# A change to a kernel

A Trainium2 kernel in raw Bass. Each change is traced through the code before it is run; then its result is given, and at the end why.

## The inputs

From the reference program:

~~~python
kernel_name = 'mk_gnn_preln_d2_gnn_r8_7b52c6'
~~~

The reference program's inputs, by name, type and shape:

~~~text
x: float32 [6250, 128]
src: int32 [100000]
dst: int32 [100000]
edge_attr_128: float32 [100000, 128]
L0_gnn_W1_nbr: float32 [128, 128]
L0_gnn_W1_root: float32 [128, 128]
L0_gnn_b1: float32 [128]
L0_gnn_W2_nbr: float32 [128, 128]
L0_gnn_W2_root: float32 [128, 128]
L0_gnn_b2: float32 [128]
L1_gnn_W: float32 [256, 384]
L1_gnn_b: float32 [256]
L1_gnn_gamma: float32 [256]
L1_gnn_beta: float32 [256]
~~~

## The kernel

This version passes the check below. Parts that the changes do not touch are left out, as marked.

~~~python
import concourse.bass as bass
from concourse import mybir
from contextlib import ExitStack
def build_gnn(nc, x, src_cols, dst_cols, src_rows, dst_rows, edge_t, w1n, w1r, w2n, w2r, b1, b2,
              wab, wc, lb, gamma_beta, out, edges):
    F32, BF16, I32, I16 = mybir.dt.float32, mybir.dt.bfloat16, mybir.dt.int32, mybir.dt.int16
    ALU = mybir.AluOpType
    ACT = mybir.ActivationFunctionType
    AX = mybir.AxisListType
    ds = bass.ds
    P = 128
    NP, F = x.shape
    NT = NP // P
    NB = 7
    NI = NT // NB
    GT = 4
    GE = GT * P
    NG = edge_t.shape[0]
    TILES = NG * GT
    E = edges
    SL = 4
    ITER = NG // SL
    H2 = 2 * F
# ... lines 24 to 33 stand in the diff
        def sb(name, shape, dt=F32):
            return ctx.enter_context(nc.sbuf_tensor(name, shape, dt))
        def dram(name, shape, dt=F32):
            return nc.dram_tensor(name, shape, dt).ap()
        def sem(name):
            return ctx.enter_context(nc.semaphore(name))
        h_tab = [dram("h0_tab", (NP, F)), dram("h1_tab", (NP, F))]
        p_tab = dram("p_tab", (NP, H2))
        z_tab = dram("z_tab", (NG, P, 2 * GE))
# ... lines 43 to 46 left out
        X = sb("X", [P, NT, F])
        H = sb("H", [P, NT, F])
        Q = sb("Q", [P, 3, NT, H2], BF16)
# ... lines 50 to 55 left out
        WAB = sb("WAB", [P, 2 * H2])
        WC = sb("WC", [P, H2])
        B1, B2 = sb("B1", [P, F]), sb("B2", [P, F])
        LB = sb("LB", [P, 2])
        GB = sb("GB", [P, 4])
        iota_i = sb("iota_i", [P, F], I32)
        iota = sb("iota", [P, F])
        upper = sb("upper", [P, F])
# ... lines 64 to 66 left out
        wneg = sb("wneg", [P, NT])
        wpos = sb("wpos", [P, NT])
        words = sb("words", [1, NG], I32)
        words2 = sb("words2", [1, NG], I32)
        inv_deg = sb("inv_deg", [P, NT])
        ones = sb("ones", [P, P])
        ones_bf = sb("ones_bf", [P, P], BF16)
        bn = sb("bn", [P, 24])
        ARENA = 11776
        arena = sb("arena", [P, ARENA])
        q_space = Q[:].rearrange("p a b c -> p (a b c)").bitcast(F32)
        def carve(space, at, *shape, dt=F32):
            n = 1
            for d in shape:
                n *= d
            w = n if dt in (F32, I32) else n // 2
            assert at + w <= space.shape[1], (at, w)
            v = space[:, at:at + w]
            if dt != F32:
                v = v.bitcast(dt)
            if len(shape) == 2:
                v = v.rearrange("p (a b) -> p a b", a=shape[0])
            elif len(shape) == 3:
                v = v.rearrange("p (a b c) -> p a b c", a=shape[0], b=shape[1])
            return v, at + w
        AGG, _ = carve(arena, 0, NT, F + 1)
# ... lines 93 to 107 left out
        group_at, a = carve(q_space, a, NG)
        rows, a = carve(q_space, a, SL * GT, F)
        onehot, a = carve(q_space, a, 2, GE)
        hs, a = carve(q_space, a, F)
        hst, a = carve(q_space, a, F)
        winhot, a = carve(q_space, a, WT, NT, dt=BF16)
        ranked, a = carve(q_space, a, WT * NT)
        rank, a = carve(q_space, a, WT)
        hist, a = carve(q_space, a, TILES)
# ... lines 117 to 135 stand in the diff
            return PS[:, ds(bank, 1), cols].rearrange("p a f -> p (a f)")
        def banks(n):
            return PS[:, n:n + 2, :].rearrange("p a b -> p (a b)")[:, 0:NB * F]
        def bc(ap, n):
            return ap.unsqueeze(2).to_broadcast([ap.shape[0], ap.shape[1], n])
        def rep(ap, n):
# ... lines 142 to 147 stand in the diff
            k.source, k.h_ready, k.stored = sem(f"{name}_source"), sem(f"{name}_h_ready"), sem(f"{name}_stored")
        def norm_sems(k, name):
            k.centred, k.squared = sem(f"{name}_centred"), sem(f"{name}_squared")
            k.squares_used = sem(f"{name}_squares_used")
            k.var, k.root = sem(f"{name}_var"), sem(f"{name}_root")
        in_idx, in_x, in_w = sem("in_idx"), ring("in_x", NI), sem("in_w")
# ... lines 154 to 166 left out
        for c in range(2):
            k = Sems()
            k.onehot_ready, k.sum_ready = sem(f"conv{c}_onehot_ready"), sem(f"conv{c}_sum_ready")
            k.sum_added = sem(f"conv{c}_sum_added")
# ... lines 171 to 184 left out
        pq.turned, pq.evicted, pq.product = sem("pq_turned"), sem("pq_evicted"), sem("pq_product")
        pq.p_ready, pq.p_stored = sem("pq_p_ready"), ring("pq_p_stored", 2)
        pq.part, pq.rest = ring("pq_part", 3), ring("pq_rest", 2)
        srt = Sems()
        srt.win_ready, srt.winhot_ready = sem("sort_win_ready"), sem("sort_winhot_ready")
        srt.hist_ready, srt.hist_taken = sem("sort_hist_ready"), sem("sort_hist_taken")
        srt.total_ready, srt.hist_turned = sem("sort_total_ready"), sem("sort_hist_turned")
        srt.hist_t_ready, srt.base_summed, srt.base_ready = (
            sem("sort_hist_t_ready"), sem("sort_base_summed"), sem("sort_base_ready"))
        srt.base_stored, srt.base_in = sem("sort_base_stored"), sem("sort_base_in")
        srt.passed_ready, srt.words_summed = sem("sort_passed_ready"), sem("sort_words_summed")
        srt.words_ready = sem("sort_words_ready")
        srt.ranked, srt.pos_ready = sem("sort_ranked"), sem("sort_pos_ready")
        p1 = Sems()
        p1.oht_ready, p1.oht_used, p1.z_ready = sem("pass1_oht_ready"), sem("pass1_oht_used"), sem("pass1_z_ready")
        p1.done, p1.stats_done = sem("pass1_done"), sem("pass1_stats_done")
        p1.edges_landed, p1.z_stored = ring("pass1_edges_landed", SL), ring("pass1_z_stored", SL)
        norm = Sems()
# ... lines 203 to 215 stand in the diff
        def stepper(eng, s, base=0):
            n = [0]
            def step(ins):
                n[0] += 1
                ins.then_inc(s, 1)
                eng.wait_ge(s, base + n[0])
            step.n = n
            return step
        def windows(eng, g, words=words):
            word = nc.values_load(words[0:1, ds(g, 1)], engines=(eng.engine,), min_val=0,
                                  max_val=64 * (NT - 1) + NT - 1,
                                  skip_runtime_bounds_check_because="src and dst lie in the padded nodes")
            return eng.snap(word // 64), eng.snap(word % 64 + 1)
        def window(w):
            return nc.s_assert_within(w, 0, NT - 1,
                                      skip_runtime_bounds_check_because="src and dst lie in the padded nodes")
        def tick(eng, reg):
            eng.reg_add(reg, reg, 1)
            return eng.snap(reg, min_val=1, max_val=NG * NT)
        def in_turn(eng, lag, body):
            lead = max(1, -(-lag // SL))
            for i in range(lead):
                for s in range(SL):
                    body(i, s)
            with eng.Fori(lead, ITER) as i:
                for s in range(SL):
# ... lines 242 to 247 stand in the diff
            if isinstance(i, int) and not 0 <= i < ITER:
                return None
            return i, s
        def rows_of(tab, i):
            return tab[ds(i * (NB * P), NB * P), :].rearrange("(j p) f -> p j f", p=P)
        def sorted_rows(g):
            return m_tab[ds(g * GE, GE), :].rearrange("(t p) f -> p t f", p=P)
        def columns(tab, g):
            return tab[:, ds(g * GT, GT)]
# ... lines 257 to 280 left out
        def _(sp):
# ... lines 282 to 316 left out
            def load_edges(g, s):
                sp.dma_start(ebuf[:, s, :], square(edge_t, g)).then_inc(p1.edges_landed[s], 16)
                sp.dma_start(d16[:, s, :], row16(dst16_tab, g)).then_inc(p1.edges_landed[s], 16)
# ... lines 320 to 323 left out
            def edges_in_z_out(i, s):
                g = i * SL + s
                if not (isinstance(i, int) and i == ITER - 1):
                    sp.wait_ge(p1.done, g + SL + 1)
                    load_edges(g + SL, s)
                sp.wait_ge(p1.z_ready, g + SL + 1)
                sp.dma_start(square(z_tab, g), zb[:, s, :]).then_inc(p1.z_stored[s], 16)
            with sp.Fori(0, ITER - 1) as i:
                for s in range(SL):
                    edges_in_z_out(i, s)
            for s in range(SL):
                edges_in_z_out(ITER - 1, s)
# ... lines 336 to 355 stand in the diff
                             ).then_inc(fin.out[i % 3], 16)
            all_stored(sp, fin.out)
        @block.gpsimd
        def _(pool):
            nc.gpsimd.iota(iota_i[:], pattern=[[1, F]], base=0, channel_multiplier=0).then_inc(iota_done, 1)
            nc.gpsimd.iota(win_i[:, 0, :], pattern=[[-P, NT]], base=0, channel_multiplier=0).then_inc(iota_done, 1)
            nc.gpsimd.iota(win_i[:, 1, :], pattern=[[P, NT]], base=0, channel_multiplier=1).then_inc(iota_done, 1)
            nc.gpsimd.iota(group_at_i, pattern=[[GE, NG]], base=0, channel_multiplier=0).then_inc(iota_done, 1)
            nc.gpsimd.memset(ones[:], 1.0)
            nc.gpsimd.memset(ones_bf[:], 1.0)
            nc.gpsimd.memset(AGG, 0.0).then_inc(agg_zeroed, 1)
            def gather_all(n, table, buf, width, freed, before):
                for g in range(NG):
                    s = g % SL
                    if g >= SL:
                        pool.wait_ge(freed, before + g - SL + 1)
                        pool.sem_inc(wait_done, 1)
# ... lines 373 to 379 left out
            gather_all(0, h_tab[0], rows, F, conv[0].group_done, 0)
            pool.wait_ge(node[0].h_ready, NI)
            nc.gpsimd.memset(AGG, 0.0).then_inc(agg_zeroed, 1)
            pool.wait_ge(node[0].stored, 16 * NI)
            gather_all(1, h_tab[1], rows, F, conv[1].group_done, 0)
            all_stored(pool, pq.p_stored)
# ... lines 386 to 404 stand in the diff
                for i in range(NI):
                    act.wait_ge(k.centred, i + 1)
                    if i >= 2:
                        act.wait_ge(k.squares_used, i - 1)
# ... lines 409 to 412 left out
            for c in range(2):
# ... lines 414 to 419 left out
                if c == 0:
                    act.sem_inc(srt.hist_taken, 1)
                with act.Fori(0, ITER) as i:
                    act.wait_ge(n.root_turned, i + 1)
                    act.sem_inc(wait_done, 1)
# ... lines 425 to 463 left out
            def evict(i, s):
                g = i * SL + s
                act.wait_ge(p1.done, g + SL + 1)
                if not (isinstance(i, int) and i == 0):
                    act.wait_ge(p1.z_stored[s], i * 16)
                    act.wait_ge(p1.stats_done, g - SL + 1)
                for h in range(2):
                    ins = nc.scalar.activation(zb[:, s, h * GE:(h + 1) * GE], PS[:, 2 * s + h, :], ACT.Identity,
                                               bias=LB[:, h:h + 1])
                ins.then_inc(p1.z_ready, 1)
            all_stored(act, pq.p_stored)
            act.wait_ge(pq.part[2], CH)
            act.sem_inc(p1.z_ready, SL)
# ... lines 477 to 511 stand in the diff
            step = stepper(dve, chain)
            dve.wait_ge(iota_done, 4)
            step(v.tensor_copy(iota[:], iota_i[:]))
            step(v.tensor_copy(wneg[:], win_i[:, 0, :]))
            step(v.tensor_copy(wpos[:], win_i[:, 1, :]))
            step(v.tensor_scalar(ident[:], iota[:], wpos[:, 0:1], None, ALU.is_equal))
            step(v.tensor_copy(group_at, group_at_i))
            step(v.tensor_scalar(upper[:], iota[:], wpos[:, 0:1], None, ALU.is_gt))
            v.tensor_copy(upper_bf[:], upper[:]).then_inc(consts, 1)
# ... lines 521 to 528 left out
            def layer_norm(k, out_ready):
                step(v.tensor_scalar(stat[:, 1, :], stat[:, 0, :], -1.0 / F, None, ALU.mult))
                for i in range(NI + 1):
                    if i < NI:
                        t = slice(i * NB, (i + 1) * NB)
                        v.tensor_tensor(H[:, t, :], X[:, t, :], bc(stat[:, 1, t], F), ALU.add).then_inc(k.centred, 1)
# ... lines 535 to 560 left out
            def add_sums(k, n, w):
# ... lines 562 to 565 left out
                v.tensor_tensor(a, a, pair_sums((n + 1) % 2, cols), ALU.add).then_inc(k.sum_added, 1)
            def sum_by_window(k, g, pair, before):
                lo, hi = windows(dve, g)
                with dve.Fori(lo, hi) as w:
                    n, w = tick(dve, pair), window(w)
                    v.scalar_tensor_tensor(onehot[:, ds(n % 2, 1), :].rearrange("p a (t b) -> p (a t) b", b=P),
                                           bc(dst_f[:, ds(g * GT, GT)], P), wneg[:, ds(w, 1)],
                                           rep(iota[:], GT), ALU.add, ALU.is_equal).then_inc(k.onehot_ready, 1)
# ... lines 574 to 578 left out
            def place_by_rank(i):
                dve.wait_ge(srt.ranked, i + 1)
                at = dve.snap(i * 3)
                v.tensor_tensor(ranked.rearrange("p (h b) -> p h b", h=2), PS[:, 4:6, 0:WT * NT // 2],
                                winhot.rearrange("p (h a) b -> p h (a b)", h=2), ALU.mult).then_inc(srt_step, 1)
                dve.wait_ge(srt_step, at + 1)
                v.tensor_reduce(rank, ranked.rearrange("p (a b) -> p a b", b=NT), AX.X, ALU.add).then_inc(srt_step, 1)
                dve.wait_ge(srt_step, at + 2)
                v.tensor_copy(pos_i[:, ds(i * WT, WT)], rank).then_inc(srt_step, 1)
                dve.wait_ge(srt_step, at + 3)
# ... lines 589 to 608 stand in the diff
            dve.wait_ge(words_in, 16)
            dve.wait_ge(floats_ready, 1)
            step(v.tensor_scalar(pos_i[:], src_i[:], 7, None, ALU.logical_shift_right))
            v.tensor_copy(src_win, pos_i[:]).then_inc(srt.win_ready, 1)
            dve.wait_ge(srt.win_ready, 1)
            for c in range(2):
                k, n = conv[c], node[c]
                dve.wait_ge(agg_zeroed, c + 1)
                dve.sem_inc(k.sum_added, 1)
                pair, before = dve.alloc_register(f"dve_pair{c}"), dve.alloc_register(f"dve_before{c}")
                dve.reg_mov(pair, 0)
                dve.reg_mov(before, 0)
                v.memset(PS[:, 0, 0:F + 1], 0.0).then_inc(k.sum_ready, 1)
# ... lines 622 to 673 left out
            def onehot_by_window(i, s, pair):
                lo, hi = windows(dve, i * SL + s)
# ... lines 676 to 681 left out
            def count_z(g, s, valid=GE):
                dve.wait_ge(p1.z_ready, g + SL + 1)
                for h in range(2):
                    ins = v.bn_stats(stats[:, h, ds(g, 1), :].rearrange("p a b -> p (a b)"),
                                     zb[:, s, h * GE:h * GE + valid])
                ins.then_inc(p1.stats_done, 1)
            dve.wait_ge(pq.part[2], CH)
            all_stored(dve, pq.p_stored)
            pair = dve.alloc_register("dve_pair2")
            dve.reg_mov(pair, 0)
            def pass1(i, s):
                if back(i, s, 0):
                    onehot_by_window(i, s, pair)
                at = back(i, s, 1)
# ... lines 696 to 698 left out
                if s == SL - 1 and not (isinstance(i, int) and i == ITER):
                    x = X[:, ds(i, 1), :].rearrange("p a f -> p (a f)")
                    v.tensor_tensor(x, x, H[:, ds(i, 1), :].rearrange("p a f -> p (a f)"), ALU.add)
            in_turn(dve, 1, pass1)
            dve.wait_ge(p1.stats_done, NG)
            nst = stepper(dve, norm.step)
            for h in range(2):
                nst(v.bn_aggr(bn[:, 2 * h:2 * h + 2], stats[:, h].rearrange("p a b -> p (a b)")))
            mv = bn[:, 0:4].rearrange("p (h k) -> p k h", k=2)
            v.tensor_scalar(bn[:, 4:6], mv[:, 1, :], EPS, None, ALU.add).then_inc(norm.var, 1)
            dve.wait_ge(norm.root, 1)
# ... lines 710 to 773 stand in the diff
                    dve.wait_ge(fin.out[i % 3], 16 * (i // 3))
                v.tensor_tensor(outs[:, i % 3, :], banks(4 + i % 2 * 2), node_tiles(X, i), ALU.add
                                ).then_inc(fin.added, 1)
        @block.tensor
        def _(pe):
            mm, turn = nc.tensor.matmul, nc.tensor.transpose
# ... lines 780 to 785 left out
            for c in range(2):
                k, n = conv[c], node[c]
                pair = pe.alloc_register(f"pe_pair{c}")
                pe.reg_mov(pair, 0)
                wn, wr, b = (W1N, W1R, B1) if c == 0 else (W2N, W2R, B2)
                pe.sem_inc(n.root_turned, 1)
                if c == 1:
                    pe.wait_ge(srt.total_ready, 1)
# ... lines 794 to 811 stand in the diff
                       ).then_inc(srt.words_summed, 1)
                with pe.Fori(0, ITER) as i:
                    for s in range(SL):
                        lo, hi = windows(pe, i * SL + s)
                        pe.wait_ge(rows_landed[s], i * (16 * GT) + 16 * GT * (c * ITER + 1))
                        with pe.Fori(lo, hi):
                            m = tick(pe, pair)
                            pe.wait_ge(k.onehot_ready, m)
                            pe.wait_ge(k.sum_added, m)
                            hot = onehot[:, ds(m % 2, 1), :].rearrange("p a e -> p (a e)")
                            for t in range(GT):
                                ins = mm(pair_sums(m % 2, slice(0, F)), rows[:, s * GT + t, :],
                                         hot[:, t * P:(t + 1) * P], start=t == 0, stop=t == GT - 1,
                                         skip_group_check=True)
                            high = hot.bitcast(BF16).rearrange("p (e k) -> p e k", k=2)
                            for t in range(GT if c == 0 else 0):
                                ins = mm(pair_sums(m % 2, slice(F, F + 1)),
                                         high[:, t * P:(t + 1) * P, 1:2].rearrange("p e k -> p (e k)"),
                                         ones_bf[:, 0:1], start=t == 0, stop=t == GT - 1, skip_group_check=True)
                            ins.then_inc(k.sum_ready, 1)
                        mm(PS[:, 7, 0:1], ones_bf[:], ones_bf[:, 0:1], start=True, stop=True).then_inc(k.group_done, 1)
                        if s == 1:
                            pe.wait_ge(srt.winhot_ready, i + (1 + c * ITER))
                            if c == 0:
                                for t in range(WT):
                                    ins = mm(PS[0:NT, 5, t:t + 1], winhot[:, t, :], ones_bf[:, 0:1],
                                             start=True, stop=True)
                                ins.then_inc(srt.hist_ready, 1)
                            else:
                                pe.wait_ge(srt.base_in, i * 16 + 16)
                                for h in range(2):
# ... lines 843 to 845 left out
                                    ins = mm(PS[:, 4 + h, 0:cols], ones[0:1, :], brow[0:1, h * cols:(h + 1) * cols],
# ... lines 847 to 851 left out
                        elif s == 2:
                            pe.wait_ge(n.root_lhs, i + 1)
                            mm(PS[:, 3, 0:F], hst, wr[:], start=True, stop=False)
                            ins = mm(PS[:, 3, 0:F], ones[0:1, :], b[0:1, :], start=False, stop=c == 0)
# ... lines 856 to 871 left out
            def turn_h(i):
# ... lines 873 to 875 left out
                for j in range(NB):
                    ins = turn(place(0, j), H[:, i * NB + j, :], ident[:])
                ins.then_inc(pq.turned, 1)
            turn_h(0)
            for c in range(CH):
# ... lines 881 to 886 left out
                for j in range(j0, j1):
                    bank = PS[:, 2 + 3 * (c % 2) + j - j0, :]
                    ins = mm(bank, ht[:, i % 2, j * F:(j + 1) * F], WAB[:], start=True, stop=True)
# ... lines 890 to 893 left out
            pair = pe.alloc_register("pe_pair2")
            pe.reg_mov(pair, 0)
            with pe.Fori(0, ITER) as i:
                for s in range(SL):
                    g = i * SL + s
                    lo, hi = windows(pe, g)
                    pe.wait_ge(p1.edges_landed[s], i * 32 + 32)
                    pe.wait_ge(p1.z_ready, g + 1)
                    for h in range(2):
                        mm(PS[:, 2 * s + h, :], WC[:, h * F:(h + 1) * F], ebuf[:, s, :], start=True, stop=False,
                           skip_group_check=True)
                    with pe.Fori(lo, hi) as w:
                        m, w = tick(pe, pair), window(w)
                        pe.wait_ge(p1.oht_ready, m)
                        hot = oht[:, ds(m % 2, 1), :].rearrange("p a e -> p (a e)")
                        for h in range(2):
                            for j in range(3):
                                part = Q[:, j, ds(w, 1), h * F:(h + 1) * F].rearrange("p a b -> p (a b)")
                                ins = mm(PS[:, 2 * s + h, :], part, hot, start=False, stop=False,
                                         skip_group_check=True)
                        ins.then_inc(p1.oht_used, 1)
                    pe.wait_ge(rows_landed[s], i * (16 * GT) + 16 * GT * (2 * ITER + 1))
                    for t in range(GT):
                        for h in range(2):
                            ins = mm(PS[:, 2 * s + h, t * P:(t + 1) * P],
# ... lines 919 to 949 stand in the diff
                    pe.wait_ge(fin.added, i - 1)
                for j in range(NB):
                    ins = turn(place(4 + i % 2 * 2, j), MSUM[:, i * NB + j, :], ident[:])
                ins.then_inc(fin.turned, 1)
def kernel(x, src, dst, edge_attr_128, L0_gnn_W1_nbr, L0_gnn_W1_root, L0_gnn_b1, L0_gnn_W2_nbr,
# ... lines 955 to 959 left out
    P, GE = 128, 512
    N, F = x.shape
    E = src.shape[0]
    NP = -(-N // P) * P
    NG = -(-E // GE)
# ... lines 965 to 970 left out
    sp, dp = padded(src, EP, N), padded(dst, EP, N)
# ... lines 972 to 991 left out
~~~

## The check

Each version is built for the chip and then run in the instruction-level simulator with its race detector on. The run must end, and the outputs must be finite and agree with the reference within bounds. A version can fail by a data race, a semaphore race, a deadlock, NaN or inf, wrong values, a read of memory that it has not written, or a refusal by the build. The simulator fills memory that was never written with NaN and refuses most reads of bytes that still belong to an earlier tile. The race detector takes semaphore waits and drains, with what follows from them, as order. Queue order serves between TensorE's matmuls and transposes, except in the row-tile case below; on another engine it does not order a compute instruction's write after an earlier compute instruction's read, whatever the distance. It also counts as data races, when nothing orders them, two engines on one PSUM bank and 32-partition quadrant, reads included; two matmuls from different row tiles of one tiling mode into one bank and quadrant; and two Pool instructions in which different Q7 cores both read or both write the same 16 partitions, the cores being counted from each operand's start partition. A wait on an engine's compute instruction covers its earlier compute instructions. Most reads of SBUF or PSUM bytes last written under another tensor's name are refused, padding included.

## Change 1, to the kernel above

~~~diff
--- before.py
+++ after.py
@@ -24,10 +24,24 @@
     MW = F + 4
     WT = 16
     KB = 112
+    BATCH = [(0, 4), (4, 7)]
+    NBT = len(BATCH)
+    BG = KB // GT
+    FIRST = (BATCH[0][1] - BATCH[0][0]) * BG
+    RZ = 8
+    DITER = NG // RZ
+    MR = 7
+    PER = 2 * MR
+    MID = 15
+    MIDS = FIRST // PER
+    OFF = [0, 2, 4, 6, 7, 9, 11, 13, PER]
+    LAST = NG - FIRST
+    SD = 4
     EPS = 1e-5
     SUBS = [(0, 3), (3, 5), (5, 7)]
     CH = len(SUBS) * NI
     assert NI * NB == NT and ITER * SL == NG and NG % 4 == 0 and NT == ITER
+    assert FIRST % PER == 0 and LAST % MR == 0 and MID * RZ >= FIRST + RZ and MID + MIDS < DITER
     HALF = NG // 2
     ctx = ExitStack()
     with ctx:
@@ -117,19 +131,19 @@
         brow, a = carve(q_space, a, WT * NT)
         hist_t, a = carve(q_space, a, TILES // KB * NT)
         base_s, a = carve(q_space, a, TILES // KB * NT)
-        total, a = carve(q_space, a, 4)
-        total_rep, a = carve(q_space, a, KB)
+        total, a = carve(q_space, a, 4, NBT)
+        total_rep, a = carve(q_space, a, NBT, KB)
         passed, a = carve(q_space, a, 2, NG)
         stat, a = carve(q_space, a, 6, NT)
         o_s, a = carve(q_space, a, 2, NB * F)
         src_win = stats[:].rearrange("p a b c -> p (a b c)")[:, 0:TILES]
-        zin, a = carve(q_space, 0, SL, 2 * GE)
-        soft, a = carve(q_space, a, SL, 2 * GE)
-        msg_t, a = carve(q_space, a, 2, GE)
-        mrow, a = carve(q_space, a, SL, GT, MW)
-        mrow_in, a = carve(q_space, a, SL, GT, MW)
-        shot, a = carve(q_space, a, 2, GE)
-        MSUM, _ = carve(arena, 0, NT, F)
+        zin, a = carve(q_space, 0, RZ, 2 * GE)
+        mrow, a = carve(q_space, a, RZ, GT, MW)
+        mrow_in, a = carve(q_space, a, MR, GT, MW)
+        shot, a = carve(q_space, a, SD, GE)
+        MSUM, a = carve(arena, 0, NT, F)
+        soft, a = carve(arena, a, RZ, GE)
+        msg_t, a = carve(arena, a, 2, GE)
         outs, _ = carve(q_space, 0, 3, NB * F)
         PS = ctx.enter_context(nc.psum_tensor("PS", [P, 8, 512], F32))
         def pair_sums(bank, cols):
@@ -142,6 +156,9 @@
             return ap.unsqueeze(1).to_broadcast([ap.shape[0], n, ap.shape[1]])
         class Sems:
             pass
+        class Mid:
+            def __init__(self, k):
+                self.k = k
         def ring(name, n):
             return [sem(f"{name}{k}") for k in range(n)]
         def table_sems(k, name):
@@ -203,13 +220,13 @@
         norm.step, norm.var, norm.root = sem("norm_step"), sem("norm_var"), sem("norm_root")
         norm.ready = sem("norm_ready")
         ms = Sems()
-        ms.z_in, ms.act_step, ms.dve_step = ring("msg_z_in", SL), sem("msg_act_step"), sem("msg_dve_step")
-        ms.abs_ready, ms.ln_ready, ms.gate_ready = sem("msg_abs_ready"), sem("msg_ln_ready"), sem("msg_gate_ready")
-        ms.soft_ready, ms.msg_t_ready, ms.turned = sem("msg_soft_ready"), sem("msg_t_ready"), sem("msg_turned")
+        ms.z_in, ms.act_step, ms.dve_step = ring("msg_z_in", RZ), sem("msg_act_step"), sem("msg_dve_step")
+        ms.abs_ready, ms.ln_ready, ms.soft_ready = sem("msg_abs_ready"), sem("msg_ln_ready"), sem("msg_soft_ready")
+        ms.msg_t_ready, ms.turned = sem("msg_t_ready"), sem("msg_turned")
         ms.row_ready, ms.scattered, ms.pads_zeroed = (
-            sem("msg_row_ready"), ring("msg_scattered", SL), sem("msg_pads_zeroed"))
+            sem("msg_row_ready"), ring("msg_scattered", RZ), sem("msg_pads_zeroed"))
         sg = Sems()
-        sg.row_in, sg.hot_ready, sg.sums_zeroed = ring("sum_row_in", SL), sem("sum_hot_ready"), sem("sum_zeroed")
+        sg.row_in, sg.hot_ready, sg.sums_zeroed = ring("sum_row_in", MR), sem("sum_hot_ready"), sem("sum_zeroed")
         sg.sum_ready, sg.sum_added, sg.summed = sem("sum_ready"), sem("sum_added"), sem("sum_summed")
         fin = Sems()
         fin.turned, fin.added, fin.out = sem("fin_turned"), sem("fin_added"), ring("fin_out", 3)
@@ -242,6 +259,43 @@
                     body(i, s)
             for n in range(lag):
                 body(ITER + n // SL, n % SL)
+        def in_eights(eng, lag, body):
+            for d in range(MID + 1):
+                if d in (0, MID):
+                    for s in range(RZ):
+                        body(d, s)
+                elif d == 1:
+                    with eng.Fori(1, MID) as i:
+                        for s in range(RZ):
+                            body(i, s)
+            with eng.Fori(1, MIDS - 1) as k:
+                for s in range(RZ):
+                    body(Mid(k), s)
+            for n in range((MID + MIDS - 1) * RZ, NG + lag):
+                body(n // RZ, n % RZ)
+        def back8(d, s, n):
+            m = -((s - n) // RZ)
+            s = s - n + m * RZ
+            if isinstance(d, int):
+                d -= m
+                return (d, s) if 0 <= d and d * RZ + s < NG else None
+            if isinstance(d, Mid):
+                return (Mid(d.k - m) if m else d), s
+            return (d - m if m else d), s
+        def group_of(d, s):
+            return (d.k + MID) * RZ + s if isinstance(d, Mid) else d * RZ + s
+        def eight_of(d):
+            return d.k + MID if isinstance(d, Mid) else d
+        def sorted_of(d, s):
+            if isinstance(d, int):
+                if not MID <= d < MID + MIDS:
+                    return []
+                k = d - MID
+            elif isinstance(d, Mid):
+                k = d.k
+            else:
+                return []
+            return [(k * PER + o, o % MR, k * 2 + o // MR) for o in range(OFF[s], OFF[s + 1])]
         def back(i, s, n):
             k = -((s - n) // SL)
             i, s = i - k if k else i, s - n + k * SL
@@ -336,20 +390,37 @@
             for s in range(SL):
                 sp.wait_ge(p1.z_stored[s], 16 * ITER)
             sp.wait_ge(p1.done, NG + SL)
-            with sp.Fori(0, ITER) as i:
-                for s in range(SL):
-                    g = i * SL + s
-                    sp.wait_ge(ms.soft_ready, g + 1)
+            def load_sorted(j, q):
+                sp.dma_start(mrow_in[:, q], sorted_rows(j)).then_inc(sg.row_in[q], 16)
+            def refill(d, s):
+                for j, q, u in sorted_of(d, s):
+                    if isinstance(j, int) and j == 0:
+                        for p in range(RZ):
+                            sp.wait_ge(ms.scattered[p], 16 * GT * (FIRST // RZ))
+                        for p in range(MR):
+                            load_sorted(p, p)
+                    if not (isinstance(j, int) and j + MR >= FIRST):
+                        sp.wait_ge(sg.summed, j + 1)
+                        load_sorted(j + MR, q)
+            def pass2(d, s):
+                at = back8(d, s, 0)
+                if at:
+                    g = group_of(*at)
+                    sp.wait_ge(ms.msg_t_ready, g + 1)
                     sp.dma_start(zin[:, s, :], square(z_tab, g)).then_inc(ms.z_in[s], 16)
-            for s in range(SL):
-                sp.wait_ge(ms.scattered[s], 16 * GT * ITER)
-            for s in range(SL):
-                sp.dma_start(mrow_in[:, s], sorted_rows(s)).then_inc(sg.row_in[s], 16)
-            with sp.Fori(0, ITER - 1) as i:
-                for s in range(SL):
-                    g = i * SL + s
-                    sp.wait_ge(sg.summed, g + 1)
-                    sp.dma_start(mrow_in[:, s], sorted_rows(g + SL)).then_inc(sg.row_in[s], 16)
+                at = back8(d, s, 3)
+                if at:
+                    refill(*at)
+            in_eights(sp, 3, pass2)
+            for s in range(RZ):
+                sp.wait_ge(ms.scattered[s], 16 * GT * len(range(s, NG, RZ)))
+            sp.wait_ge(sg.summed, FIRST)
+            for q in range(MR):
+                load_sorted(FIRST + q, q)
+            with sp.Fori(0, LAST // MR - 1) as t:
+                for q in range(MR):
+                    sp.wait_ge(sg.summed, t * MR + (FIRST + q + 1))
+                    load_sorted(t * MR + (FIRST + MR + q), q)
             for i in range(NI):
                 sp.wait_ge(fin.added, i + 1)
                 sp.dma_start(rows_of(out, i), outs[:, i % 3, :].rearrange("p (j f) -> p j f", f=F)
@@ -386,19 +457,18 @@
             gather_all(2, p_tab, prow, H2, p1.done, SL)
             pool.wait_ge(p1.done, NG + SL)
             nc.gpsimd.memset(mrow[:, :, :, F:MW].rearrange("p a b c -> p (a b) c"), 0.0).then_inc(ms.pads_zeroed, 1)
+            pool.wait_ge(p1.stats_done, NG)
+            for q in range(SL):
+                pool.wait_ge(p1.z_stored[q], 16 * ITER)
+            nc.gpsimd.memset(MSUM.rearrange("p a b -> p (a b)"), 0.0).then_inc(sg.sums_zeroed, 1)
             pool.wait_ge(srt.pos_ready, ITER)
             for g in range(NG):
-                s = g % SL
+                s = g % RZ
                 pool.wait_ge(ms.row_ready, g + 3)
                 for k in range(GT):
                     t = g * GT + k
                     nc.gpsimd.indirect_dma_start(m_tab, bass.IndirectOffsetOnAxis(pos_i[:, t:t + 1], 0),
                                                  mrow[:, s, k, :], None).then_inc(ms.scattered[s], 16)
-                if g == 0:
-                    pool.wait_ge(p1.stats_done, NG)
-                    for q in range(SL):
-                        pool.wait_ge(p1.z_stored[q], 16 * ITER)
-                    nc.gpsimd.memset(MSUM.rearrange("p a b -> p (a b)"), 0.0).then_inc(sg.sums_zeroed, 1)
         @block.scalar
         def _(act):
             def squares(k):
@@ -477,35 +547,53 @@
             in_turn(act, 0, evict)
             act.wait_ge(norm.var, 1)
             nc.scalar.activation(bn[:, 6:8], bn[:, 4:6], ACT.Sqrt).then_inc(norm.root, 1)
-            def softened(i, s):
-                g = i * SL + s
+            def gates(d, s):
+                act.wait_ge(ms.z_in[s], eight_of(d) * 16 + 16)
+                nc.scalar.activation(zin[:, s, 0:GE], zin[:, s, 0:GE], ACT.Sigmoid, bias=bn[:, 10:11], scale=bn[:, 8:9])
+            def size(d, s):
+                g = group_of(d, s)
+                act.wait_ge(ms.msg_t_ready, g + 1)
+                nc.scalar.activation(soft[:, s, :], zin[:, s, GE:2 * GE], ACT.Abs, bias=bn[:, 11:12], scale=bn[:, 9:10]
+                                     ).then_inc(ms.abs_ready, 1)
+            def small_power(d, s):
+                g = group_of(d, s)
                 act.wait_ge(ms.abs_ready, g + 1)
                 nc.scalar.activation(soft[:, s, :], soft[:, s, :], ACT.Exp, scale=-1.0).then_inc(ms.act_step, 1)
+            def logarithm(d, s):
+                g = group_of(d, s)
                 act.wait_ge(ms.act_step, g + 1)
                 nc.scalar.activation(soft[:, s, :], soft[:, s, :], ACT.Ln, bias=1.0).then_inc(ms.ln_ready, 1)
-            def gate(i, s):
-                g = i * SL + s
-                act.wait_ge(ms.soft_ready, g + SL + 1)
-                nc.scalar.activation(soft[:, s, 0:GE], soft[:, s, 0:GE], ACT.Exp, scale=-1.0
-                                     ).then_inc(ms.gate_ready, 1)
-            def take_rows(i, s):
-                g, q = i * SL + s, s % 2
+            def take_rows(d, s):
+                g, q = group_of(d, s), s % 2
                 act.wait_ge(ms.turned, g + 3)
-                if not (isinstance(i, int) and i == 0):
-                    act.wait_ge(ms.scattered[s], i * (16 * GT))
+                if not (isinstance(d, int) and d == 0):
+                    act.wait_ge(ms.scattered[s], eight_of(d) * (16 * GT))
                 nc.scalar.copy(mrow[:, s, :, 0:F], PS[:, 2 + q, :].rearrange("p (a b) -> p a b", b=F))
                 nc.scalar.copy(mrow[:, s, :, F:F + 1].rearrange("p a b -> p (a b)"), columns(src_f, g)
                                ).then_inc(ms.row_ready, 1)
-            def pass2(i, s):
-                for n, stage in ((0, softened), (1, gate), (3, take_rows)):
-                    at = back(i, s, n)
+            def four(d, s, stage):
+                for n in range(SL):
+                    at = back8(d, s + n, 0)
                     if at:
                         stage(*at)
-            nc.scalar.preload_act_table_set("natural_log_exp_and_others")
+            def pass2(d, s):
+                def rows(n):
+                    at = back8(d, s + n, SL)
+                    if at:
+                        take_rows(*at)
+                if s % SL == 0:
+                    four(d, s, gates)
+                    rows(0)
+                    four(d, s, size)
+                    rows(1)
+                    four(d, s, small_power)
+                    rows(2)
+                    four(d, s, logarithm)
+                    rows(3)
             act.wait_ge(norm.ready, 1)
             act.wait_ge(ms.pads_zeroed, 1)
             act.sem_inc(ms.row_ready, 2)
-            in_turn(act, 3, pass2)
+            in_eights(act, SL, pass2)
         @block.vector
         def _(dve):
             v = nc.vector
@@ -589,20 +677,27 @@
                 dve.sem_inc(srt.pos_ready, 1)
             def sort_tables():
                 dve.wait_ge(srt.hist_taken, ITER + 1)
-                step(v.tensor_reduce(total[0:NT, 0:1], hist[0:NT, :], AX.X, ALU.add))
-                v.tensor_scalar(total_rep[0:NT, :], ones[0:NT, 0:KB], total[0:NT, 0:1], None, ALU.mult
-                                ).then_inc(srt.total_ready, 1)
+                for b, (k0, k1) in enumerate(BATCH):
+                    step(v.tensor_reduce(total[0:NT, 0, b:b + 1], hist[0:NT, k0 * KB:k1 * KB], AX.X, ALU.add))
+                for b in range(NBT):
+                    ins = v.tensor_scalar(total_rep[0:NT, b, :], ones[0:NT, 0:KB], total[0:NT, 0, b:b + 1], None, ALU.mult)
+                ins.then_inc(srt.total_ready, 1)
                 dve.wait_ge(srt.hist_turned, 1)
                 v.tensor_copy(hist_t[0:KB, :], PS[0:KB, 4, 0:TILES // KB * NT]).then_inc(srt.hist_t_ready, 1)
-                step(v.tensor_copy(total[0:NT, 1:2], PS[0:NT, 6, 0:1]))
-                step(v.tensor_tensor(total[0:NT, 2:3], total[0:NT, 1:2], total[0:NT, 0:1], ALU.add))
-                step(v.tensor_scalar(total[0:NT, 3:4], total[0:NT, 1:2], 1.0 - GE, None, ALU.add))
-                step(v.tensor_scalar(passed[0:NT, 0, :], group_at[0:NT, :], total[0:NT, 2:3], 64.0, ALU.is_ge, ALU.mult))
-                step(v.tensor_scalar(passed[0:NT, 1, :], group_at[0:NT, :], total[0:NT, 3:4], None, ALU.is_ge))
+                step(v.tensor_copy(total[0:NT, 1, :], PS[0:NT, 6, 0:NBT]))
+                step(v.tensor_tensor(total[0:NT, 2, :], total[0:NT, 1, :], total[0:NT, 0, :], ALU.add))
+                step(v.tensor_scalar(total[0:NT, 3, :], total[0:NT, 1, :], 1.0 - GE, None, ALU.add))
+                for b, (k0, k1) in enumerate(BATCH):
+                    at, g = group_at[0:NT, 0:(k1 - k0) * BG], slice(k0 * BG, k1 * BG)
+                    step(v.tensor_scalar(passed[0:NT, 0, g], at, total[0:NT, 2, b:b + 1], 64.0, ALU.is_ge, ALU.mult))
+                    step(v.tensor_scalar(passed[0:NT, 1, g], at, total[0:NT, 3, b:b + 1], None, ALU.is_ge))
                 v.tensor_tensor(passed[0:NT, 0, :], passed[0:NT, 0, :], passed[0:NT, 1, :], ALU.add
                                 ).then_inc(srt.passed_ready, 1)
                 dve.wait_ge(srt.base_summed, 1)
-                v.tensor_copy(base_s[0:KB, :], PS[0:KB, 5, 0:TILES // KB * NT]).then_inc(srt.base_ready, 1)
+                for k0, k1 in BATCH:
+                    ins = v.tensor_scalar(base_s[0:KB, k0 * NT:k1 * NT], PS[0:KB, 5, k0 * NT:k1 * NT],
+                                          float(k0 * KB * P), None, ALU.add)
+                ins.then_inc(srt.base_ready, 1)
                 dve.wait_ge(srt.words_summed, 1)
                 v.tensor_scalar(words2[:], PS[0:1, 6, 0:NG], -1.0, None, ALU.add).then_inc(srt.words_ready, 1)
             dve.wait_ge(natural_stored, 32)
@@ -710,64 +805,68 @@
             inverse_root(nst, bn[:, 4:6], bn[:, 6:8], bn[:, 14:16], bn[:, 16:18])
             nst(v.tensor_tensor(bn[:, 8:10], bn[:, 14:16], GB[:, 0:2], ALU.mult))
             nst(v.tensor_tensor(bn[:, 18:20], mv[:, 0, :], bn[:, 8:10], ALU.mult))
-            nst(v.tensor_tensor(bn[:, 10:12], GB[:, 2:4], bn[:, 18:20], ALU.subtract))
-            nst(v.tensor_scalar(bn[:, 12:13], bn[:, 8:9], -1.0, None, ALU.mult))
-            v.tensor_scalar(bn[:, 13:14], bn[:, 10:11], -1.0, None, ALU.mult).then_inc(norm.ready, 1)
-            def take_z(i, s):
-                g = i * SL + s
-                dve.wait_ge(ms.z_in[s], i * 16 + 16)
-                if not (isinstance(i, int) and i == 0):
-                    dve.wait_ge(ms.gate_ready, g - SL + 1)
-                v.tensor_scalar(zin[:, s, 0:GE], zin[:, s, 0:GE], bn[:, 12:13], bn[:, 13:14], ALU.mult, ALU.add
-                                ).then_inc(ms.dve_step, 1)
-                v.tensor_scalar(zin[:, s, GE:2 * GE], zin[:, s, GE:2 * GE], bn[:, 9:10], bn[:, 11:12],
-                                ALU.mult, ALU.add).then_inc(ms.dve_step, 1)
-                dve.wait_ge(ms.dve_step, g * 2 + 2)
-                v.tensor_scalar(soft[:, s, :].bitcast(I32), zin[:, s, :].bitcast(I32), 0x7FFFFFFF, None,
-                                ALU.bitwise_and).then_inc(ms.abs_ready, 1)
-            def soften(i, s):
-                g = i * SL + s
-                dve.wait_ge(ms.ln_ready, g + 1)
-                v.scalar_tensor_tensor(soft[:, s, :], zin[:, s, :], 0.0, soft[:, s, :], ALU.max, ALU.add
-                                       ).then_inc(ms.soft_ready, 1)
-            def message(i, s):
-                g, q = i * SL + s, s % 2
-                dve.wait_ge(ms.gate_ready, g + 1)
-                dve.wait_ge(ms.turned, g + 1)
-                v.tensor_tensor(msg_t[:, q, :], soft[:, s, 0:GE], soft[:, s, GE:2 * GE], ALU.mult
-                                ).then_inc(ms.msg_t_ready, 1)
-            def pass2(i, s):
-                for n, stage in ((0, take_z), (1, soften), (2, message)):
-                    at = back(i, s, n)
-                    if at:
-                        stage(*at)
-            dve.wait_ge(norm.ready, 1)
-            dve.sem_inc(ms.soft_ready, SL)
-            in_turn(dve, 2, pass2)
-            pair, before = dve.alloc_register("dve_pair3"), dve.alloc_register("dve_before3")
+            v.tensor_tensor(bn[:, 10:12], GB[:, 2:4], bn[:, 18:20], ALU.subtract).then_inc(norm.ready, 1)
+            pair = dve.alloc_register("dve_pair3")
+            past = [dve.alloc_register(f"dve_before3_{k}") for k in range(SD - 1)]
             dve.reg_mov(pair, 0)
-            dve.reg_mov(before, 0)
+            for p in past:
+                dve.reg_mov(p, 0)
             def add_sum(n):
                 dve.wait_ge(sg.sum_ready, n)
                 dve.wait_ge(sg.sum_added, n)
-                a = MSUM[:, ds(dve.snap(before, min_val=0, max_val=NT - 1), 1), :].rearrange("p a b -> p (a b)")
-                v.tensor_tensor(a, a, pair_sums((n + 1) % 2, slice(0, F)), ALU.add).then_inc(sg.sum_added, 1)
+                at = dve.snap(past[-1], min_val=0, max_val=NT - 1)
+                a = MSUM[:, ds(at, 1), :].rearrange("p a b -> p (a b)")
+                v.tensor_tensor(a, a, PS[:, ds((n + 1) % SD + SD, 1), 0:F].rearrange("p a b -> p (a b)"), ALU.add
+                                ).then_inc(sg.sum_added, 1)
+                for k in range(SD - 2, 0, -1):
+                    dve.reg_mov(past[k], past[k - 1])
+            def sum_sorted(j, q, u):
+                lo, hi = windows(dve, j, words2)
+                dve.wait_ge(sg.row_in[q], u * 16 + 16)
+                src = mrow_in[:, q, :, F:F + 1].rearrange("p a b -> p (a b)")
+                with dve.Fori(lo, hi) as w:
+                    n, w = tick(dve, pair), window(w)
+                    v.scalar_tensor_tensor(shot[:, ds(n % SD, 1), :].rearrange("p a (t b) -> p (a t) b", b=P),
+                                           bc(src, P), wneg[:, ds(w, 1)], rep(iota[:], GT),
+                                           ALU.add, ALU.is_equal).then_inc(sg.hot_ready, 1)
+                    add_sum(n)
+                    dve.reg_mov(past[0], w)
+            def scale_z(d, s):
+                g = group_of(d, s)
+                dve.wait_ge(ms.abs_ready, g + 1)
+                v.tensor_scalar(zin[:, s, GE:2 * GE], zin[:, s, GE:2 * GE], bn[:, 9:10], bn[:, 11:12],
+                                ALU.mult, ALU.add).then_inc(ms.dve_step, 1)
+            def soften(d, s):
+                g = group_of(d, s)
+                dve.wait_ge(ms.ln_ready, g + 1)
+                dve.wait_ge(ms.dve_step, g + 1)
+                v.scalar_tensor_tensor(soft[:, s, :], zin[:, s, GE:2 * GE], 0.0, soft[:, s, :], ALU.max, ALU.add
+                                       ).then_inc(ms.soft_ready, 1)
+            def message(d, s):
+                g, q = group_of(d, s), s % 2
+                dve.wait_ge(ms.soft_ready, g + 1)
+                dve.wait_ge(ms.turned, g + 1)
+                v.tensor_tensor(msg_t[:, q, :], zin[:, s, 0:GE], soft[:, s, :], ALU.mult).then_inc(ms.msg_t_ready, 1)
+            def pass2(d, s):
+                for n, stage in ((0, scale_z), (1, soften), (2, message)):
+                    at = back8(d, s, n)
+                    if at:
+                        stage(*at)
+                if back8(d, s, 0):
+                    for j, q, u in sorted_of(d, s):
+                        sum_sorted(j, q, u)
+            dve.wait_ge(norm.ready, 1)
+            dve.sem_inc(ms.msg_t_ready, RZ)
+            for k in range(1, SD):
+                v.memset(PS[:, SD + (k + 1) % SD, 0:F], 0.0).then_inc(sg.sum_ready, 1)
             dve.wait_ge(sg.sums_zeroed, 1)
             dve.sem_inc(sg.sum_added, 1)
-            v.memset(PS[:, 0, 0:F], 0.0).then_inc(sg.sum_ready, 1)
-            with dve.Fori(0, ITER) as i:
-                for s in range(SL):
-                    lo, hi = windows(dve, i * SL + s, words2)
-                    dve.wait_ge(sg.row_in[s], i * 16 + 16)
-                    src = mrow_in[:, s, :, F:F + 1].rearrange("p a b -> p (a b)")
-                    with dve.Fori(lo, hi) as w:
-                        n, w = tick(dve, pair), window(w)
-                        v.scalar_tensor_tensor(shot[:, ds(n % 2, 1), :].rearrange("p a (t b) -> p (a t) b", b=P),
-                                               bc(src, P), wneg[:, ds(w, 1)], rep(iota[:], GT),
-                                               ALU.add, ALU.is_equal).then_inc(sg.hot_ready, 1)
-                        add_sum(n)
-                        dve.reg_mov(before, w)
-            add_sum(tick(dve, pair))
+            in_eights(dve, 2, pass2)
+            with dve.Fori(0, LAST // MR) as t:
+                for q in range(MR):
+                    sum_sorted(t * MR + (FIRST + q), q, t + 2 * MIDS)
+            for k in range(SD - 1):
+                add_sum(tick(dve, pair))
             for i in range(NI):
                 dve.wait_ge(fin.turned, i + 1)
                 if i >= 3:
@@ -794,18 +893,20 @@
                     blocks = TILES // KB
                     for blk in range(blocks):
                         turn(PS[0:KB, 4, blk * NT:(blk + 1) * NT], hist[0:NT, blk * KB:(blk + 1) * KB], ident[0:NT, 0:NT])
-                    mm(PS[0:NT, 6, 0:1], upper[0:NT, 0:NT], total[0:NT, 0:1], start=True, stop=True
+                    mm(PS[0:NT, 6, 0:NBT], upper[0:NT, 0:NT], total[0:NT, 0, :], start=True, stop=True
                        ).then_inc(srt.hist_turned, 1)
                     pe.wait_ge(srt.hist_t_ready, 1)
-                    mm(PS[0:KB, 5, 0:blocks * NT].rearrange("p (k w) -> p k w", w=NT), total_rep[0:NT, :],
-                       rep(upper[0:NT, 0:NT], blocks), start=True, stop=False, skip_group_check=True)
-                    mm(PS[0:KB, 5, 0:blocks * NT], upper[0:KB, 0:KB], hist_t[0:KB, :], start=False, stop=False,
+                    mm(PS[0:KB, 5, 0:blocks * NT], upper[0:KB, 0:KB], hist_t[0:KB, :], start=True, stop=False,
                        skip_group_check=True)
-                    for blk in range(blocks - 1):
-                        rest = blocks - 1 - blk
-                        ins = mm(PS[0:KB, 5, (blk + 1) * NT:blocks * NT].rearrange("p (k w) -> p k w", w=NT),
-                                 ones[0:KB, 0:KB], rep(hist_t[0:KB, blk * NT:(blk + 1) * NT], rest),
-                                 start=False, stop=rest == 1, skip_group_check=True)
+                    for bt, (k0, k1) in enumerate(BATCH):
+                        ins = mm(PS[0:KB, 5, k0 * NT:k1 * NT].rearrange("p (k w) -> p k w", w=NT),
+                                 total_rep[0:NT, bt, :], rep(upper[0:NT, 0:NT], k1 - k0), start=False, stop=False,
+                                 skip_group_check=True)
+                        for blk in range(k0, k1 - 1):
+                            rest = k1 - 1 - blk
+                            ins = mm(PS[0:KB, 5, (blk + 1) * NT:k1 * NT].rearrange("p (k w) -> p k w", w=NT),
+                                     ones[0:KB, 0:KB], rep(hist_t[0:KB, blk * NT:(blk + 1) * NT], rest),
+                                     start=False, stop=bt == NBT - 1 and rest == 1, skip_group_check=True)
                     ins.then_inc(srt.base_summed, 1)
                     pe.wait_ge(srt.passed_ready, 1)
                     mm(PS[0:1, 6, 0:NG], ones[0:NT, 0:1], passed[0:NT, 0, :], start=True, stop=True
@@ -919,31 +1020,42 @@
                                      prow[:, s * GT + t, h * F:(h + 1) * F], ident[:], start=False, stop=t == GT - 1,
                                      skip_group_check=True)
                     ins.then_inc(p1.done, 1)
-            def turn_msg(i, s):
-                g, q = i * SL + s, s % 2
-                pe.wait_ge(ms.msg_t_ready, g + 1)
+            pair = pe.alloc_register("pe_pair3")
+            pe.reg_mov(pair, 0)
+            def sum_sorted(j, q):
+                lo, hi = windows(pe, j, words2)
+                with pe.Fori(lo, hi):
+                    m = tick(pe, pair)
+                    pe.wait_ge(sg.hot_ready, m)
+                    pe.wait_ge(sg.sum_added, m)
+                    for t in range(GT):
+                        hot = shot[:, ds(m % SD, 1), t * P:(t + 1) * P].rearrange("p a e -> p (a e)")
+                        ins = mm(PS[:, ds(m % SD + SD, 1), 0:F].rearrange("p a b -> p (a b)"), mrow_in[:, q, t, 0:F],
+                                 hot, start=t == 0, stop=t == GT - 1)
+                    ins.then_inc(sg.sum_ready, 1)
+                mm(PS[:, 0, 0:1], ones_bf[:], ones_bf[:, 0:1], start=True, stop=True).then_inc(sg.summed, 1)
+            def turn_msg(d, s):
+                g, q = group_of(d, s), s % 2
+                pe.wait_ge(ms.msg_t_ready, g + (RZ + 1))
                 pe.wait_ge(ms.row_ready, g + 1)
                 for t in range(GT):
                     ins = turn(PS[:, 2 + q, t * P:(t + 1) * P], msg_t[:, q, t * P:(t + 1) * P], ident[:])
                 ins.then_inc(ms.turned, 1)
+            def pass2(d, s):
+                at = back8(d, s, 2)
+                if at:
+                    turn_msg(*at)
+                if back8(d, s, 0):
+                    for j, q, u in sorted_of(d, s):
+                        sum_sorted(j, q)
             pe.wait_ge(norm.ready, 1)
             pe.sem_inc(ms.turned, 2)
-            in_turn(pe, 0, turn_msg)
-            pair = pe.alloc_register("pe_pair3")
-            pe.reg_mov(pair, 0)
-            with pe.Fori(0, ITER) as i:
-                for s in range(SL):
-                    lo, hi = windows(pe, i * SL + s, words2)
-                    with pe.Fori(lo, hi):
-                        m = tick(pe, pair)
-                        pe.wait_ge(sg.hot_ready, m)
-                        pe.wait_ge(sg.sum_added, m)
-                        for t in range(GT):
-                            hot = shot[:, ds(m % 2, 1), t * P:(t + 1) * P].rearrange("p a e -> p (a e)")
-                            ins = mm(pair_sums(m % 2, slice(0, F)), mrow_in[:, s, t, 0:F], hot,
-                                     start=t == 0, stop=t == GT - 1)
-                        ins.then_inc(sg.sum_ready, 1)
-                    mm(PS[:, 7, 0:1], ones_bf[:], ones_bf[:, 0:1], start=True, stop=True).then_inc(sg.summed, 1)
+            in_eights(pe, 2, pass2)
+            with pe.Fori(0, LAST // MR) as t:
+                for q in range(MR):
+                    sum_sorted(t * MR + (FIRST + q), q)
+            for k in range(SD - 2):
+                tick(pe, pair)
             pe.wait_ge(sg.sum_added, pe.snap(tick(pe, pair) + 1))
             for i in range(NI):
                 if i >= 2:
~~~

### Trace

1. Hunks, in order.
- Constants: BATCH, FIRST, RZ, MR, SD, OFF.
- Carves: total and total_rep per batch. zin, mrow (RZ=8), mrow_in (7) and shot (4) go in q_space; soft and msg_t go in arena.
- Helpers: Mid, in_eights, back8, group_of, sorted_of.
- Semaphores: z_in and scattered grow to 8, row_in to 7; gate_ready goes.
- SP: z loads are interleaved with sorted loads of batch 1.
- Pool: the MSUM memset moves ahead of the scatters.
- ACT: Sigmoid/Abs/Exp/Ln in fours.
- DVE: per-batch sort tables, new stages, a sum pipeline of depth 4 on banks 4–7.
- PE: per-batch base sums, turns lagging by 2, interleaved sums.

2. Sizes. The seven KB blocks give TILES=784, so NG=196, ITER=NT=49, FIRST=112, LAST=84, MIDS=8, DITER=24. Asserts: 112%14=0, 84%7=0, 120>=120, 23<24. Q holds 3·49·256 bf16 = 18816 words. zin 8192 + mrow 4224 + mrow_in 3696 + shot 2048 = 18160. Arena: 6272+4096+1024 = 11392 of 11776. The first q_space chain grows by 116 words; its start is left out, and the printed part is about 9500.

3. Does in_eights cover each group once? d=0, Fori 1..14, d=15, Mid(1..6) = d 16..21, then n from 176 to 196+lag. `back8(15,0,3)` gives (14,5), and sorted_of is empty there. Mid(1) stepping back gives Mid(0), which is 15. At n=176, d=22 gives k=7. Sorted j runs 0..111, with u=j//7. At (24,4) stage 0 yields g=196 and None. ACT's fours at (24,4) skip gates and take rows 192..195. Complete.

4. Sort tables. The totals are reduced over tiles 0:448 and 448:784. Bank 6 receives `upper` times both total columns, an exclusive window prefix for each batch. In bank 5 the K=112 matmul over all 343 columns has start=True, and every later one accumulates on columns already written. The stop falls at bt=1, rest=1. base_s of batch 2 adds 4·112·128=57344, equal to FIRST·512. `passed` compares local group starts with local totals, and `group_at[0:NT, 0:(k1-k0)*BG]` has 112 and 84 entries, so the words are batch-local as required. total_ready on the last instruction covers the earlier one.

5. Does soft in arena race with pass-1 buffers? ACT first passes `act.wait_ge(ms.z_in[s], ...)`; SP issued that load after all z_stored and `p1.done, NG + SL`. norm.ready covers DVE's pass-1 reads. Closed for soft. msg_t follows through ln_ready.

6. Moved MSUM memset. It lost the row_ready wait that preceded it. It retains p1.done (PE readers), stats_done NG (DVE readers) and every z_stored. DVE waits sums_zeroed before in_eights.

7. Elementwise hazards, slot s, group g. The load waits msg_t_ready g+1; with 8 preset, message g-8 is complete, and through ln_ready so are ACT's reads. size overwrites soft on the same count. scale_z waits abs_ready g+1, so Abs has read raw z. soften waits ln_ready and dve_step, each counted once per group. message reads the sigmoid half after soft_ready, which stands behind ln_ready and thus ACT's earlier gate. The values are sigmoid(z) and max(y,0)+ln(1+exp(-|y|)), as intended. bn[:,8:12] is complete at norm.ready.

8. Turning. message g waits turned g+1 (preset 2: turn g-2), freeing msg_t[q]. turn g waits msg_t_ready g+9 and row_ready g+1 (rows through g-2), freeing bank 2+q. take_rows waits turned g+3 and scattered[s] at 64·eight. Every group's four scatters land before the next use of the slot, so SP's 896 can be met only by groups 0..111. The final counts are 25·64 for s<4 and 24·64 otherwise.

9. Sum pipeline. The memsets fill banks 6, 7, 4 and add 3 to sum_ready. Adds n=1,2,3 read 6, 7, 4; n=4 reads bank 5, product m=1, with sum_ready at 4. PE m waits sum_added m, meaning adds through m-1, and bank m%4+4 was last added at n=m-1. DVE n reads the bank of product n-3 while PE may be on n-2..n, all other banks. shot slot n is rewritten after add n-1 waited for product n-4. MSUM adds are ordered by `dve.wait_ge(sg.sum_added, n)`. Could PE's first increment stand in for a memset's? It follows hot_ready 1, which covers the memsets.

10. Window registers. After n=3, past = w3, w2, w1; n=4 uses w1. The tail adds W+1..W+3 use the last three. The final count is 1+W+3=W+4; PE ticks two, then one, plus 1 = W+4. Then banks 4–7 are free for fin.

11. Is there a cycle at the middle? SP at body 123 loads z123 (message 115), waits for scatters through 111, loads sorted 0..6, then waits summed 1. ACT block 120 needs z up to 123, already issued. It does gates, row 116, sizes, row 117, powers, row 118, logs, row 119. DVE body 120 needs size 120, ln 119 and turned 119, then sums 0 and 1. PE body 120 turns 118, needing row 116, before its sums. Row 118 needs that turn; row 119 needs turn 119, PE body 121, with message 119 behind ln 120, which precedes row 119. No loop. For a later s=4, sums 7 and 8 need SP's refills at body s=3 and 4 after sums 0 and 1, from four bodies earlier. ACT's next gates need z at s=7, after SP refilled s=3, which PE has summed by then. It moves on.

12. mrow_in reuse. load j+7 waits summed j+1; the `summed` matmul follows PE's reads, and hot_ready covers DVE's column read. The last batch: waits FIRST, loads 112..118, loop to 195, and DVE's u=16+t matches.

13. m_tab: batch-2 scatters fly while batch 1 is read. Rows are disjoint at 57344. The passing kernel already left scatters from different slots unordered in m_tab, so real addresses appear to be what is compared; a conservative treatment remains possible. The batch-1 range is completely written by groups 0..111.

14. PSUM: ACT reads 2–3 and the dummy matmul writes bank 0, idle after norm.ready. The net semaphore growth is ten; the total cannot be formed. Many snapped registers appear in unrolled bodies; their limit is not shown. The activation-table preload is removed; the Trainium skill's page "ScalarE: Activation LUTs" says a compiler back-end pass puts the needed loads ahead of activations.

15. Weighing: no certain or schedule-dependent fault was found. The riskiest new access is the load of sorted batch-1 rows beside batch-2 scatters, closed by `sp.wait_ge(ms.scattered[p], 16 * GT * (FIRST // RZ))` and the `float(k0 * KB * P)` offset. What remains is a builder limit or a coarse view of m_tab. The forecast is a pass.

Verdict before the run: it passes the check (chance of passing: 80 in 100).

### Result

The version passed the check. It also gave the right result on a Trainium2 chip.

## Why change 1 passed

A near version deadlocked:

~~~text
DeadlockException: Deadlock detected!
simulate(): machine quiescent with 17 timeline(s) still parked — deadlock:
  core 0 I-11966: parked on SemWait { wait: SyncWait { sync_type: semaphore, id: 219, ant_name: Some("msg_turned"), wait_mode: sem_ge_imm, wait_value: Some(3), wait_reg: None }, receive_overhead_ns: 8 }
  core 0 I-14268: parked on SemWait { wait: SyncWait { sync_type: semaphore, id: 238, ant_name: Some("sum_zeroed"), wait_mode: sem_ge_imm, wait_value: Some(1), wait_reg: None }, receive_overhead_ns: 11 }
[cut]
~~~

From that version to this one:

~~~diff
--- before.py
+++ after.py
@@ -458,4 +458,8 @@
             pool.wait_ge(p1.done, NG + SL)
             nc.gpsimd.memset(mrow[:, :, :, F:MW].rearrange("p a b c -> p (a b) c"), 0.0).then_inc(ms.pads_zeroed, 1)
+            pool.wait_ge(p1.stats_done, NG)
+            for q in range(SL):
+                pool.wait_ge(p1.z_stored[q], 16 * ITER)
+            nc.gpsimd.memset(MSUM.rearrange("p a b -> p (a b)"), 0.0).then_inc(sg.sums_zeroed, 1)
             pool.wait_ge(srt.pos_ready, ITER)
             for g in range(NG):
@@ -466,9 +470,4 @@
                     nc.gpsimd.indirect_dma_start(m_tab, bass.IndirectOffsetOnAxis(pos_i[:, t:t + 1], 0),
                                                  mrow[:, s, k, :], None).then_inc(ms.scattered[s], 16)
-                if g == 0:
-                    pool.wait_ge(p1.stats_done, NG)
-                    for q in range(SL):
-                        pool.wait_ge(p1.z_stored[q], 16 * ITER)
-                    nc.gpsimd.memset(MSUM.rearrange("p a b -> p (a b)"), 0.0).then_inc(sg.sums_zeroed, 1)
         @block.scalar
         def _(act):
@@ -1056,5 +1055,5 @@
                 for q in range(MR):
                     sum_sorted(t * MR + (FIRST + q), q)
-            for k in range(SD - 1):
+            for k in range(SD - 2):
                 tick(pe, pair)
             pe.wait_ge(sg.sum_added, pe.snap(tick(pe, pair) + 1))
~~~

The easiest break was at the start of pass 2. DVE executes `dve.wait_ge(sg.sums_zeroed, 1)` before `in_eights(dve, 2, pass2)`, so no message is computed until Pool has zeroed MSUM. Here Pool's memset stands ahead of the scatter loop and waits only for pass-1 work, so DVE is released.

In the near version the memset stood under `if g == 0`, behind `pool.wait_ge(ms.row_ready, g + 3)`. With 2 preset, that asks for row 0. Row 0 is copied after ACT's `act.wait_ge(ms.turned, g + 3)`, value 3. Turned starts at 2, and turn 0 needs `pe.wait_ge(ms.msg_t_ready, g + (RZ + 1))`, value 9: 8 preset plus message 0, which DVE has not reached. The message prints both ends: `msg_turned` at 3 and `sum_zeroed` at 1. The waiting engines are inferred from the code; the cut lines hide Pool and PE.

The third hunk closes a later hang. With W windows, sum_added ends at 1 + W + 3 = W+4. `range(SD - 2)` makes PE wait for W+4. `range(SD - 1)` would wait for W+5, which never comes. That fault alone was not run. The rule, that a wait needs an increment not itself behind that wait, comes from the code and the message.

The trace in hindsight. The forecast was right, but the start-up cycle was never traced. Step 6 named the moved memset and the DVE wait and checked only hazards; step 11 sought a cycle only at the middle. Step 10 did recount the tail correctly at W+4.

Step 11 is false in "SP's refills at body s=3 and 4": OFF starts 0, 2, so j=0 and j=1 both belong to s=0, and both refills, for sums 7 and 8, fall in body s=3.

Step 13 guessed how m_tab accesses are compared. Steps 2 and 14 left the carve start, semaphore total and register limit open. The pass settles these for the checker; the correct chip result shows the kernel builds and runs there.

To carry over. When a consumer's one-time wait moves ahead of an interleaved pipeline, trace the awaited instruction's own earlier waits on its queue for the first item, and recount the closing wait when the pipeline depth changes.
